# A change to a kernel

A Trainium2 kernel in raw Bass. Each change is traced through the code before it is run; then its result is given, and at the end why.

## The inputs

The reference program's inputs, by name, type and shape:

~~~text
x: float32 [2048, 128]
adj: float32 [2048, 2048]
L0_gnn_W_proj: float32 [128, 128]
L0_gnn_b_proj: float32 [128]
L0_gnn_W_gcn: float32 [128, 128]
L0_gnn_b_gcn: float32 [128]
L0_ffn_Wg: float32 [128, 8]
L0_ffn_bg: float32 [8]
L0_ffn_bias: float32 [8]
L0_ffn_W1: float32 [8, 128, 256]
L0_ffn_b1: float32 [8, 256]
L0_ffn_W2: float32 [8, 256, 128]
L0_ffn_b2: float32 [8, 128]
L1_gnn_w: float32 [128, 128]
L1_ffn_ln1_w: float32 [128]
L1_ffn_ln2_w: float32 [128]
L1_ffn_wq: float32 [128, 128]
L1_ffn_wk: float32 [64, 128]
L1_ffn_wv: float32 [64, 128]
L1_ffn_wo: float32 [128, 128]
L1_ffn_router_w: float32 [8, 128]
L1_ffn_w1: float32 [8, 341, 128]
L1_ffn_w2: float32 [8, 128, 341]
L1_ffn_w3: float32 [8, 341, 128]
~~~

## The kernel

This version passes the check below. Parts that the changes do not touch are left out, as marked.

~~~python
from contextlib import ExitStack
import concourse.bass as bass
from concourse import mybir
F32 = mybir.dt.float32
F16 = mybir.dt.float16
BF16 = mybir.dt.bfloat16
I32 = mybir.dt.int32
ALU = mybir.AluOpType
ACT = mybir.ActivationFunctionType
AX_X = mybir.AxisListType.X
P = 128
T = 2048
D = 128
NT = T // P
CW = 512
NC = T // CW
TPC = CW // P
NEG = -1e30
TOP = 350
LIMIT = TOP
EPS_LN = 1e-5
EPS_RMS = 1e-6
E0 = 8
H0 = 256
K0 = H0 // P
E1 = 8
H1 = 341
KS1 = [(0, 128), (128, 128), (256, 85)]
NH = 4
NKV = 2
HD = 32
SX = 32.0
SW = 256.0
SH = 8.0
SQ = 8.0
class Chain:
    def __init__(self, eng, sem):
        self.eng, self.sem, self.done, self.here = eng, sem, 0, 0
        self.base = 0
    def __call__(self, ins):
        ins.then_inc(self.sem, 1)
        self.here += 1
        self.eng.wait_ge(self.sem, self.base + self.here)
    def turn(self, i, per):
        if self.here:
            self.done += self.here
            self.here = 0
        self.base = i * per + self.done
    def turn_ends(self, per):
        assert self.here == per, (self.here, per)
        self.here = 0
    def loop_ends(self, turns, per):
        self.done += turns * per
        self.base = self.done
def program(nc, x_in, adj_t, adj_in, w_proj, b_proj, w_gcn, b_gcn, f0_wg, f0_bg, f0_bias, f0_w1, f0_b1,
            f0_w2, f0_b2, g1_w, ln1, ln2, wq, wk, wv, wo, w_router, f1_w1, f1_w2, f1_w3, cos_t, sin_t, out):
    with ExitStack() as ctx:
        def sb(name, shape, dt=F32):
            return ctx.enter_context(nc.sbuf_tensor(name, shape, dt))
        def sem(name):
            return ctx.enter_context(nc.semaphore(name))
        A = sb("A", [P, NT, T])
        x = sb("x", [P, NT, D])
        xn = sb("xn", [P, NT, D])
        G = sb("G", [P, NT, D])
        R = sb("R", [P, 5 * T])
# ... lines 67 to 78 left out
        bst = sb("bst", [P, NT, 6])
        mv = sb("mv", [P, NT, 2])
        ve = sb("ve", [P, NT])
        rstd = sb("rstd", [P, NT])
        rd = sb("rd", [P, NT])
        dis = sb("dis", [P, NT])
        lg = xT[:, 0:10 * NT * 8].rearrange("p (n t e) -> p n t e", n=10, e=8)
        sm = sb("sm", [P, 12, NT])
        comb = sb("comb", [P, NT, 8])
        cnt = sb("cnt", [P, 4])
        factor = sb("factor", [P, 4])
        st_b1 = sb("st_b1", [P, 2, K0])
        b1 = sb("b1", [P, 2, K0])
        b1s = sb("b1s", [P, 2, K0])
        flag = sb("flag", [1, 1], I32)
        FB = 3
        fbuf = R[:, 0:FB * T].rearrange("p (b t) -> p b t", b=FB)
        mbuf = R[:, FB * T:(FB + 1) * T].bitcast(BF16).rearrange("p (b t) -> p b t", b=2)
        h2T = R[:, 4 * T:5 * T]
        deg_rows = h2T[:, 0:CW]
        a_row, f_row, e_row, c_row = (R[:, n * T:(n + 1) * T] for n in range(4))
        rT = xT[:, 0:2 * CW].rearrange("p (b t) -> p b t", b=2)
        gen = xT[:, 2 * CW:2 * CW + 8]
        thr, bit, cand, ge = (gen[:, n:n + 1].bitcast(I32) for n in range(4))
        thr_f, cand_f, cnt_f, need_f = gen[:, 0:1], gen[:, 2:3], gen[:, 4:5], gen[:, 5:6]
        st_w1 = R[:, 0:512].rearrange("p (s h) -> p s h", s=2)
        st_w2 = R[:, 512:1024].rearrange("p (s k d) -> p s k d", s=2, k=K0)
        w1h = R[:, 1024:1280].bitcast(F16).rearrange("p (s h) -> p s h", s=2)
        w1l = R[:, 1280:1536].bitcast(F16).rearrange("p (s h) -> p s h", s=2)
        w2h = R[:, 1536:1792].bitcast(F16).rearrange("p (s k d) -> p s k d", s=2, k=K0)
        w2l = R[:, 1792:2048].bitcast(F16).rearrange("p (s k d) -> p s k d", s=2, k=K0)
# ... lines 110 to 123 left out
        cos_sb = R[:, 2 * T:3 * T]
        sin_sb = R[:, 3 * T:4 * T]
# ... lines 126 to 129 left out
        WQ, WQR, WK, WKR, WV, WR = 0, 128, 256, 320, 384, 448
        o += 456
        A16 = A[:, :, :].bitcast(F16)
        KQ = 3 * HD
        def slot(c, j, n=1):
            return A[:, j:j + n, CW * c:CW * c + CW]
        def half(c, j, k):
            return A16[:, j, 2 * CW * c + CW * k:2 * CW * c + CW * k + CW]
        def queries(c, h):
            return half(c, h // 2, h % 2)
        def keys(c, kv):
            return half(c, 2, kv)
        def values(t, kv):
            o = CW * (t // TPC) + NKV * HD * (t % TPC) + HD * kv
            return A[:, 3, o:o + HD]
        def q16(c, part):
            return half(c, 4, part)
        def k16(c, part):
            return half(c, 5, part)[0:NKV * HD]
# ... lines 149 to 172 left out
        def g_hi(b, k):
            n = 3 * b + k
            return half(3, 6 + n // 2, n % 2)
        def g_lo(b, k):
            n = 3 * b + k
            return half(3, n // 2, n % 2)
        xT16 = xT[:, :].bitcast(F16)
        lg1 = R[:, 2 * T:2 * T + 10 * NT * 8].rearrange("p (n t e) -> p n t e", n=10, e=8)
        th, tl = xT16[:, 0:T], xT16[:, T:2 * T]
        ps = ctx.enter_context(nc.psum_tensor("ps", [P, 8, CW], F32))
        s_x = [sem(f"x_chunk{g}_loaded") for g in range(NC)]
        s_first = sem("first_operands_loaded")
        s_small = sem("small_loaded")
        s_A = [sem(f"adj_tile_{j}_loaded") for j in range(NT)]
        s_const = sem("constants_made")
        s_cpool = sem("pool_steps")
        s_dve = sem("vector_steps")
        s_acts = sem("scalar_steps")
        s_var = sem("variance_ready")
        s_rstd = sem("rstd_ready")
        s_xn = sem("rows_normalised")
        s_tr = sem("rows_transposed")
        s_pre_ev = sem("transposed_copied")
        s_h2p = sem("h2_product")
        s_h2 = sem("h2_ready")
        s_gp = sem("g_product")
        s_G = sem("g_ready")
        s_sq = sem("square_ready")
        s_F = sem("filtered_ready")
        s_mask = sem("mask_ready")
        s_cntp = sem("tile_counted")
        s_aggp = sem("tile_aggregated")
# ... lines 205 to 231 left out
        s_add0 = sem("expert0_added")
# ... lines 233 to 238 left out
        s_out = sem("output_stored")
# ... lines 240 to 254 left out
        s_attw = sem("attention_weights_loaded")
# ... lines 256 to 297 left out
        s_add1 = sem("expert1_added")
        steps = [(c, j) for c in range(NC) for j in [*range(TPC * c + TPC - 1, TPC * c - 1, -1), *range(TPC * c)]]
        def first_step(c, j):
            return j == TPC * c + TPC - 1
        def last_step(c, j):
            return j == (TPC * c - 1 if c else 0)
        def max_units(c):
            return [("max", t, h, b) for t in range(TPC * c, TPC * c + TPC) for h in range(NH) for b in range(c + 1)]
        def neg_units(c):
            return [("neg", c, h) for h in range(NH)]
        def filled_by_pe(what):
            return what[0] in ("max", "neg", "out", "tr", "logit", "w", "t", "qa", "qb", "ka", "kb", "v")
        before = {(0, 0): [("w", 3)],
                  (0, 1): [("v", 2), ("qa", 2), ("qb", 2), ("qsum", 2)],
                  (0, 2): [("qlow", 2), ("ka", 2), ("kb", 2), ("ksum", 2)],
                  (0, 3): [("klow", 2)],
                  (1, 0): [("qa", 3), ("qb", 3), ("qsum", 3)],
                  (1, 1): [("qlow", 3), ("ka", 3), ("kb", 3), ("ksum", 3)],
# ... lines 316 to 342 left out
        TAIL_BANK = 7
        EARLY, LATE = slice(0, NT - TPC), slice(NT - TPC, NT)
        def unit_bank(what):
            return TAIL_BANK if what[0] in ("out", "tr", "logit") and what[1] == NC - 1 else 4 + unit_no[what] % 2
        H_BANKS = (0, 1, 6, 7)
        ROUTE_STEPS = 23
# ... lines 349 to 355 left out
        def many_entries(eng):
            eng.wait_ge(s_flag, 1)
            return eng.If(eng.value_load(flag[0:1, 0:1], min_val=0, max_val=1) > 0)
        def pick(chain, dve, n, L, lg):
            eq, key, km = lg[:, 1], lg[:, 2], sm[:, 5]
            value, hot = sm[:, n], lg[:, 3 + n]
            bc = lambda v: v.unsqueeze(2).broadcast_to([P, NT, 8])
            chain(dve.reduce_max(value, L, AX_X))
            chain(dve.tensor_tensor(eq, L, bc(value), ALU.is_equal))
            chain(dve.tensor_tensor(key, eq, rev[:, :, :], ALU.mult))
            chain(dve.reduce_max(km, key, AX_X))
            chain(dve.tensor_tensor(hot, key, bc(km), ALU.is_equal))
            if n == 0:
                chain(dve.scalar_tensor_tensor(out=lg[:, 5], in0=hot, scalar=NEG, in1=L, op0=ALU.mult, op1=ALU.add))
        def combine_weights(chain, eng, w1, w2, lg):
            bc = lambda v: v.unsqueeze(2).broadcast_to([P, NT, 8])
            chain(eng.tensor_tensor(lg[:, 6], lg[:, 3], bc(w1), ALU.mult))
            chain(eng.tensor_tensor(lg[:, 7], lg[:, 4], bc(w2), ALU.mult))
            return eng.tensor_tensor(comb[:, :, :], lg[:, 6], lg[:, 7], ALU.add)
        @block.sync
        def _(sp):
            for g in range(NC):
                w = slice(TPC * g, TPC * g + TPC)
                sp.dma_start(x[:, w, :], x_in[:, w, :]).then_inc(s_x[g], 16)
            for j in range(NT):
                sp.dma_start(A[:, j, :], adj_t[j]).then_inc(s_A[j], 16)
            def load_expert0(s, e):
                sp.dma_start(st_w1[:, s, :], f0_w1[bass.ds(e, 1), :, :].rearrange("a p h -> (a p) h")).then_inc(s_ld0[s], 16)
                sp.dma_start(st_w2[:, s, :, :], f0_w2[bass.ds(e, 1), :, :, :].rearrange("a p k d -> (a p) k d")).then_inc(s_ld0[s], 16)
                sp.dma_start(st_b1[:, s, :], f0_b1[bass.ds(e, 1), :, :].rearrange("a p k -> (a p) k")).then_inc(s_ld0[s], 16)
            with many_entries(sp):
                sp.dma_start(a_row, adj_in[0]).then_inc(g_load, 16)
                with sp.Fori(1, NT) as i:
                    sp.wait_ge(g_sq, i)
                    sp.dma_start(a_row, adj_in[bass.ds(i, 1), :, :].rearrange("a p t -> (a p) t")).then_inc(g_load, 16)
                sp.wait_ge(g_mm, 4 * NT + 2)
            sp.wait_ge(s_aggp, NT)
            sp.wait_ge(s_cntp, NT)
            load_expert0(0, 0)
            load_expert0(1, 1)
            sp.wait_ge(s_w00, 2)
            with sp.Fori(1, E0 // 2) as i:
                for s in range(2):
                    sp.wait_ge(s_w2, 2 * i + s - 1)
                    load_expert0(s, 2 * i + s)
            sp.wait_ge(s_add0, E0 * NC + 2)
            for dst, src in ((cos_sb, cos_t), (sin_sb, sin_t)):
                for h in range(NH):
                    sp.dma_start(dst[HD * h:HD * h + HD, :], src).then_inc(s_attw, 16)
            for dst, src in ((wq32, wq), (wk32, wk), (wv32, wv), (wo32, wo), (wr32, w_router)):
                sp.dma_start(dst, src).then_inc(s_attw, 16)
            def load_expert1(s, e):
                sp.dma_start(v13[:, s, 0, :], f1_w1[bass.ds(e, 1), :, :].rearrange("a p h -> (a p) h")).then_inc(s_ld1[s], 16)
                sp.dma_start(v13[:, s, 1, :], f1_w3[bass.ds(e, 1), :, :].rearrange("a p h -> (a p) h")).then_inc(s_ld1[s], 16)
                sp.dma_start(v2[:, s, 0:2, :], f1_w2[bass.ds(e, 1), 0:2 * P, :].rearrange("a (k p) d -> (a p) k d", p=P)
                             ).then_inc(s_ld1[s], 16)
                sp.dma_start(v2[0:KS1[2][1], s, 2, :], f1_w2[bass.ds(e, 1), 2 * P:H1, :].rearrange("a p d -> (a p) d")
                             ).then_inc(s_ld1[s], 16)
            for c in range(NC):
                for done, src, dst, heads, order in ((s_qlo, q16, queries, NH, (0, 1, 0)), (s_klo, k16, keys, NKV, (0, 0, 1))):
                    sp.wait_ge(done, c + 1)
                    for n, part in enumerate(order):
                        for h in range(heads):
                            sp.dma_start(dst(c, h)[HD * n:HD * n + HD], src(c, part)[HD * h:HD * h + HD]
                                         ).then_inc(s_stack[c], 16)
            sp.wait_ge(s_tail, 1)
            load_expert1(0, 0)
            load_expert1(1, 1)
            with sp.Fori(1, E1 // 2) as i:
                for s in range(2):
                    sp.wait_ge(s_w22, 2 * i + s)
                    load_expert1(s, 2 * i + s)
            for g in range(NC):
                sp.wait_ge(s_add1, (E1 - 1) * NC + g + 1 + 2)
                sp.dma_start(out[:, TPC * g:TPC * g + TPC, :], x[:, TPC * g:TPC * g + TPC, :]).then_inc(s_out, 16)
            sp.wait_ge(s_out, 16 * NC)
        @block.gpsimd
        def _(pool):
            chain = Chain(pool, s_cpool)
            pool.memset(neg_half[:, :], -0.5)
            pool.memset(ones[:, :], 1.0)
            for n, v in enumerate((SW, 1.0, SH)):
                pool.memset(factor[:, n:n + 1], v)
            pool.memset(ones_b[:, :], 1.0)
            chain(pool.memset(ident[:, :], 0.0))
            pool.affine_select(out=ident[:, :], in_=ident[:, :], compare_op=ALU.not_equal, fill=1.0, base=0,
                               pattern=[[-1, P]], channel_multiplier=1).then_inc(s_const, 1)
            pool.iota(rev[:, :, :], pattern=[[0, NT], [-1, 8]], base=8, channel_multiplier=0,
                      allow_small_or_imprecise_dtypes=True).then_inc(s_const, 1)
            def inverse_root(n, g):
                pool.wait_ge(s_var, n)
                pool.tensor_tensor(rstd[:, TPC * g:TPC * g + TPC], ve[:, TPC * g:TPC * g + TPC],
                                   neg_half[:, 0:TPC], ALU.pow).then_inc(s_rstd, 1)
            for g in range(NC):
                inverse_root(g + 1, g)
            for g in range(NC):
                inverse_root(NC + g + 1, g)
            def times(out, v, n):
                f = factor[:, n:n + 1]
                if len(v.shape) == 3:
                    f = f.unsqueeze(2)
                return pool.tensor_tensor(out, v, f.broadcast_to(list(v.shape)), ALU.mult)
            flat0 = lambda v, s: v[:, s].rearrange("p k d -> p (k d)")
            def split_expert0(s, count, free):
                pool.wait_ge(s_ld0[s], 48 * count)
                times(st_w1[:, s], st_w1[:, s], 0)
                chain(times(flat0(st_w2, s), flat0(st_w2, s), 0))
                if free is not None:
                    pool.wait_ge(s_y0, free)
                chain(times(w1h[:, s], st_w1[:, s], 1))
                times(b1[:, s, :], st_b1[:, s, :], 1)
                times(b1s[:, s, :], st_b1[:, s, :], 2)
                pool.tensor_tensor(w1l[:, s], st_w1[:, s], w1h[:, s], ALU.subtract).then_inc(s_w1s, 1)
                chain(times(flat0(w2h, s), flat0(st_w2, s), 1))
                pool.tensor_tensor(w2l[:, s], st_w2[:, s], w2h[:, s], ALU.subtract).then_inc(s_w2, 1)
            split_expert0(1, 1, None)
            with pool.Fori(1, E0 // 2) as i:
                chain.turn(i - 1, 6)
                for s in range(2):
                    split_expert0(s, i + 1, (2 * i + s - 1) * NC + 4)
                chain.turn_ends(6)
            chain.loop_ends(E0 // 2 - 1, 6)
            pool.wait_ge(s_degv, 1)
            pool.tensor_tensor(dis[:, :], sm[:, 11, :], neg_half[:, :], ALU.pow).then_inc(s_dis, 1)
            pool.wait_ge(s_dis, 1)
            chain(pool.memset(mask_ts[:, :], 0.0))
            chain(pool.memset(mask_st[:, :], 0.0))
            chain(pool.affine_select(out=mask_ts[:, :], in_=mask_ts[:, :], compare_op=ALU.is_ge, fill=NEG, base=0,
                                     pattern=[[-1, P]], channel_multiplier=1))
            chain(pool.affine_select(out=mask_st[:, :], in_=mask_st[:, :], compare_op=ALU.is_ge, fill=NEG, base=0,
                                     pattern=[[1, P]], channel_multiplier=-1))
            chain(pool.tensor_copy(ident_b[:, :], ident[:, :]))
            pool.tensor_copy(ident_h[:, :], ident[:, :]).then_inc(s_mc, 1)
            pool.wait_ge(s_mc, 1)
            for g in range(NC):
                w = slice(TPC * g, TPC * g + TPC)
                pool.wait_ge(s_var, 2 * NC + g + 1)
                chain(pool.tensor_tensor(rstd[:, w], ve[:, w], neg_half[:, 0:TPC], ALU.pow))
# ... lines 494 to 510 left out
            def split_expert1(s, count, free):
                pool.wait_ge(s_ld1[s], 64 * count)
                times(v13[:, s], v13[:, s], 3)
                chain(times(flat0(v2, s), flat0(v2, s), 0))
                if free is not None:
                    pool.wait_ge(s_y1, free)
                chain(times(v13h[:, s], v13[:, s], 1))
                pool.tensor_tensor(v13l[:, s], v13[:, s], v13h[:, s], ALU.subtract).then_inc(s_w13, 1)
                chain(times(flat0(v2h, s), flat0(v2, s), 1))
                pool.tensor_tensor(v2l[:, s], v2[:, s], v2h[:, s], ALU.subtract).then_inc(s_w22, 1)
            split_expert1(0, 1, None)
            split_expert1(1, 1, None)
            for g in range(NC):
                w = slice(TPC * g, TPC * g + TPC)
                pool.wait_ge(s_ms, g + 1)
                pool.tensor_tensor(rd[:, w], ve[:, w], neg_half[:, 0:TPC], ALU.pow).then_inc(s_r2, 1)
            with pool.Fori(1, E1 // 2) as i:
                chain.turn(i - 1, 6)
                for s in range(2):
                    split_expert1(s, i + 1, (2 * i + s - 1) * NC + 4)
                chain.turn_ends(6)
            chain.loop_ends(E1 // 2 - 1, 6)
        @block.scalar
        def _(act):
            for dst, src in first:
                act.dma_start(dst, src).then_inc(s_first, 16)
            for dst, src in small:
                act.dma_start(dst, src).then_inc(s_small, 16)
            act.wait_ge(s_first, 16 * len(first))
            for g in range(NC):
                act.wait_ge(s_h2p, g + 1)
                act.activation(h2T[:, CW * g:CW * g + CW], ps[:, 4 + g, :], ACT.Tanh, bias=cols[:, 0:1]).then_inc(s_h2, 1)
            for j in range(NT):
                act.wait_ge(s_sq, j + 1)
                act.activation(fbuf[:, j % FB, :], fbuf[:, j % FB, :], ACT.Tanh).then_inc(s_F, 1)
            def features(done):
                for g in range(NC):
                    act.activation(xT[:, CW * g:CW * g + CW], ps[:, g, :], ACT.Relu, bias=cols[:, 1:2]).then_inc(done, 1)
# ... lines 549 to 561 left out
            def high_parts(n):
                g = n % NC
                act.wait_ge(s_tr, NC + n + 1)
                act.activation(xh[:, CW * g:CW * g + CW], ps[:, n % 2 + 6, :], ACT.Copy, scale=SX).then_inc(s_xhi, 1)
# ... lines 566 to 570 left out
            def relu(i, gg, k):
                s, u = gg // NC, gg * K0 + k
                act.wait_ge(s_h0, 8 * K0 * i + u + 1)
                act.wait_ge(s_hlo, 8 * K0 * i + u + 1)
                act.wait_ge(s_y0, 8 * i + gg + 1)
                act.activation(h32[:, u % 4, :], ps[:, H_BANKS[u % 4], :], ACT.Relu, bias=b1[:, s, k:k + 1],
                               scale=1.0 / (SX * SW))
                act.activation(hh_hi[:, gg % 4, k, :], ps[:, H_BANKS[u % 4], :], ACT.Relu, bias=b1s[:, s, k:k + 1],
                               scale=SH / (SX * SW)).then_inc(s_relu, 1)
            def bias2_copy(half):
                act.wait_ge(s_cT, half + 1)
                act.activation(combT[:, 2 * CW * half:2 * CW * half + 2 * CW], ps[0:8, 4:6, :], ACT.Copy).then_inc(s_cTc, 1)
# ... lines 583 to 597 left out
            def aggregate_copy(c):
                act.wait_ge(s_agg1, c + 1)
                if c >= 2:
                    act.wait_ge(s_z, c - 1)
                act.activation(hagg[:, c % 2, :], ps[:, c % 2, :], ACT.Copy).then_inc(s_hagg, 1)
            def elu_exp(c):
                act.wait_ge(s_zn, c + 1)
                act.activation(ez[:, c % 2, :], ez[:, c % 2, :], ACT.Exp).then_inc(s_ez, 1)
            def high1(c):
                act.wait_ge(s_tr1, c + 1)
                act.activation(th[:, CW * c:CW * c + CW], ps[:, 3, :], ACT.Copy, scale=SX).then_inc(s_thi, 1)
            def high_queries(c):
                act.wait_ge(s_qr, c + 1)
                act.activation(q16(c, 0), rope[:, 2, :], ACT.Copy).then_inc(s_qhi, 1)
            def values_and_high_keys(c):
                act.wait_ge(s_vp, c + 1)
                act.activation(A[:, 3, CW * c:CW * c + TPC * NKV * HD], ps[:, 3, 0:TPC * NKV * HD],
                               ACT.Copy, scale=1.0 / (SX * SW)).then_inc(s_V, 1)
                high_keys(c)
            def high_keys(c):
                act.wait_ge(s_kr, c + 1)
                act.activation(k16(c, 0), rope[0:NKV * HD, 5, :], ACT.Copy).then_inc(s_khi, 1)
            aggregate_copy(0)
            elu_exp(0)
# ... lines 622 to 632 left out
            def high_of_rows(c):
                act.wait_ge(s_rm, unit_no[("tr", c)] + 1)
                act.activation(th[:, CW * c:CW * c + CW], ps[:, unit_bank(("tr", c)), :], ACT.Copy, scale=SX).then_inc(s_thi, 1)
            def router_exp(n, w):
                act.wait_ge(s_route, n * ROUTE_STEPS + 2)
                act.activation(lg1[:, 2, w], lg1[:, 1, w], ACT.Exp).then_inc(s_re, 1)
            for n, (c, j) in enumerate(steps):
                t0 = max(0, P * (j - TPC * c))
                for pair in range(2):
# ... lines 642 to 644 left out
                    act.activation(Pb[:, n % 2, 2 * pair:2 * pair + 2, t0:CW], ps[:, 2 * pair:2 * pair + 2, t0:CW], ACT.Exp,
                                   scale=1.0 / (SQ * SQ * float(HD) ** 0.5)).then_inc(s_p, 1)
                for what in units_at[(c, j)]:
                    if what[0] == "tr":
# ... lines 649 to 666 left out
            def silu(i, u):
                k = u % 3
                r = KS1[k][1]
                act.wait_ge(s_h1, 24 * i + u + 1)
                act.wait_ge(s_hh, 24 * i + u + 1)
                act.activation(silu_sb[0:r, k, :], ps[0:r, k, :], ACT.Silu, scale=1.0 / (SX * SW)).then_inc(s_silu, 1)
            def high_hidden(i, u):
                gg, k = u // 3, u % 3
                r = KS1[k][1]
                act.wait_ge(s_hh, 24 * i + u + 1 + 3)
                act.wait_ge(s_y1, 8 * i + gg + 1)
                act.activation(g_hi(gg % 4, k)[0:r], g32[0:r, u % 6, :], ACT.Copy).then_inc(s_ghi, 1)
# ... lines 679 to 692 left out
        def _(pe):
            def transpose_rows(g, bank):
                for q in range(TPC):
                    last = pe.transpose(ps[:, bank, P * q:P * q + P], xn[:, TPC * g + q, :], ident[:, :])
                last.then_inc(s_tr, 1)
            pe.wait_ge(s_const, 1)
            for g in range(NC):
                pe.wait_ge(s_xn, g + 1)
# ... lines 701 to 742 left out
            def degree_sums(j0, j1):
                for j in range(j0, j1):
                    for c in range(NC):
                        last = pe.matmul(ps[32 * c:32 * c + 32, 5, :], ones[:, :], A[:, j, CW * c:CW * c + CW],
                                         start=(j == 0), stop=(j == NT - 1))
                if j1 == NT:
                    last.then_inc(s_degr, 1)
            def degrees():
                pe.wait_ge(s_degrc, 1)
                for q in range(TPC):
                    last = pe.transpose(ps[:, 5, P * q:P * q + P], deg_rows[:, P * q:P * q + P], ident[:, :])
                last.then_inc(s_degc, 1)
# ... lines 755 to 797 left out
            def output(i, gg):
# ... lines 799 to 803 left out
                pe.wait_ge(s_hlo, 8 * K0 * i + (gg + 1) * K0 + 4)
                pe.wait_ge(s_add0, 8 * i + gg + 1)
                for q in range(TPC):
                    n = 0
# ... lines 808 to 813 left out
            def bias2_transpose(half):
                pe.wait_ge(s_comb, 1)
                pe.wait_ge(s_degv, 1)
                if half:
                    pe.wait_ge(s_cTc, 1)
                for t in range(2 * TPC):
                    last = pe.transpose(ps[0:8, 4 + t // TPC, P * (t % TPC):P * (t % TPC) + P], comb[:, 2 * TPC * half + t, :],
                                        ident[:, :])
                last.then_inc(s_cT, 1)
            def bias2_product(half):
                pe.wait_ge(s_cTc, 2)
                if half:
                    pe.wait_ge(s_b2a, 1)
                for t in range(2 * TPC):
                    tt = 2 * TPC * half + t
                    last = pe.matmul(ps[:, 4 + t // TPC, P * (t % TPC):P * (t % TPC) + P], combT[:, P * tt:P * tt + P],
                                     b2_sb[:, :], start=True, stop=True)
                last.then_inc(s_b2, 1)
# ... lines 832 to 871 left out
            def times_w(c):
                pe.wait_ge(s_hagg, c + 1)
                if c:
                    pe.wait_ge(s_x3, c)
                for q in range(TPC):
                    last = pe.matmul(ps[:, 2, P * q:P * q + P], hagg[:, c % 2, P * q:P * q + P], wmat[:, 2, :],
                                     start=True, stop=True)
                last.then_inc(s_z, 1)
            def transposed_rows(c):
                pe.wait_ge(s_hn, c + 1)
                if c:
                    pe.wait_ge(s_V, c)
                for q in range(TPC):
                    last = pe.transpose(ps[:, 3, P * q:P * q + P], frow[:, c % 2, P * q:P * q + P], ident[:, :])
                last.then_inc(s_tr1, 1)
            def product3(dst, w0, w1, g):
                for n, (b, a) in enumerate(((0, th), (0, tl), (1, th))):
                    last = pe.matmul(dst, watt[:, b, w0:w1], a[:, CW * g:CW * g + CW], start=(n == 0), stop=(n == 2))
                return last
            def query_products(c):
                if c == 0:
                    pe.wait_ge(s_attws, 1)
                else:
                    pe.wait_ge(s_kr, c)
                pe.wait_ge(s_tlo, c + 1)
                product3(ps[:, 6, :], WQ, WQR, c)
                product3(ps[:, 7, :], WQR, WK, c).then_inc(s_qp, 1)
            def value_products(bank, c):
                for q in range(TPC):
                    t = TPC * c + q
                    for n, (a, b) in enumerate(((th, 0), (tl, 0), (th, 1))):
                        last = pe.matmul(bank[:, NKV * HD * q:NKV * HD * (q + 1)], a[:, P * t:P * t + P],
                                         watt[:, b, WV:WR], start=(n == 0), stop=(n == 2))
                return last
            COLUMNS = {"qa": (WQ, WQR), "qb": (WQR, WK), "ka": (WK, WKR), "kb": (WKR, WV)}
            def key_value_products(c):
                value_products(ps[:, 3, :], c).then_inc(s_vp, 1)
                pe.wait_ge(s_qr, c + 1)
                product3(ps[0:NKV * HD, 6, :], WK, WKR, c)
                product3(ps[0:NKV * HD, 7, :], WKR, WV, c).then_inc(s_kp, 1)
            early = max_units(0) + neg_units(0)
            assert len(early) == 20
            def unit(what):
# ... lines 915 to 917 left out
                if what[0] == "max":
                    _, t, h, b = what
                    if (t % TPC, h, b) == (0, 0, 0):
                        pe.wait_ge(s_stack[t // TPC], 16 * 3 * (NH + NKV))
                    diagonal = b == t // TPC
                    width = P * (t % TPC + 1) if diagonal else CW
# ... lines 924 to 977 left out
            def scores(n, h):
# ... lines 979 to 982 left out
                if first_step(c, j):
                    pe.wait_ge(s_rmf, unit_no[("neg", c, NH - 1)] + 1)
                    pe.wait_ge(s_mc, c + 2)
                if n and h % 2 == 0:
# ... lines 987 to 1032 left out
            def hidden1(i, gg):
                s, g = gg // NC, gg % NC
                if g == 0:
                    pe.wait_ge(s_w13, 2 * i + s + 1)
                for k, (k0, r) in enumerate(KS1):
                    u = 3 * gg + k
                    for m, (free, ready) in enumerate(((s_silu, s_h1), (s_hh, s_h3))):
                        pe.wait_ge(free, 24 * i + u + 1)
                        for n, (w, a) in enumerate(((v13h, th), (v13h, tl), (v13l, th))):
                            last = pe.matmul(ps[0:r, 3 * m + k, :], w[:, s, m, k0:k0 + r], a[:, CW * g:CW * g + CW],
                                             start=(n == 0), stop=(n == 2))
                        last.then_inc(ready, 1)
            def output1(i, gg):
# ... lines 1046 to 1048 left out
                pe.wait_ge(s_glo, 24 * i + 3 * (gg + 1) + 6)
                pe.wait_ge(s_add1, 8 * i + gg + 1)
                for q in range(TPC):
                    n = 0
# ... lines 1053 to 1077 left out
        def _(dve):
            chain = Chain(dve, s_dve)
            def rows(v, g):
                return v[:, TPC * g:TPC * g + TPC, :].rearrange("p a d -> p (a d)")
            def statistics(g, src):
                for t in range(TPC * g, TPC * g + TPC):
                    last = dve.bn_stats(bst[:, t, :], src[:, t, :])
                chain(last)
                for t in range(TPC * g, TPC * g + TPC):
                    last = dve.bn_aggr(mv[:, t, :], bst[:, t, :])
                chain(last)
                dve.tensor_scalar(ve[:, TPC * g:TPC * g + TPC], mv[:, TPC * g:TPC * g + TPC, 1], EPS_LN, None,
                                  ALU.add).then_inc(s_var, 1)
            def normalise(n, g, src, dst):
                dve.wait_ge(s_rstd, n)
                for t in range(TPC * g, TPC * g + TPC):
                    last = dve.tensor_scalar(dst[:, t, :], src[:, t, :], mv[:, t, 0:1], rstd[:, t:t + 1], ALU.subtract, ALU.mult)
                last.then_inc(s_xn, 1)
# ... lines 1096 to 1103 left out
            def square(j):
                dve.wait_ge(s_A[j], 16)
                if j >= FB:
                    dve.wait_ge(s_aggp, j - FB + 1)
                    dve.wait_ge(s_mask, j - FB + 1)
                dve.scalar_tensor_tensor(out=fbuf[:, j % FB, :], in0=A[:, j, :], scalar=0.0, in1=A[:, j, :],
                                         op0=ALU.max, op1=ALU.mult).then_inc(s_sq, 1)
            def mask(j):
                dve.wait_ge(s_F, j + 1)
                if j >= 2:
                    dve.wait_ge(s_cntp, j - 1)
                dve.tensor_scalar(mbuf[:, j % 2, :], fbuf[:, j % FB, :], 0.0, None, ALU.is_gt).then_inc(s_mask, 1)
            square(0)
            for g in range(NC):
# ... lines 1118 to 1126 left out
            chain(dve.reduce_max(cnt[0:1, 1:2], ps[0:1, 6, 0:P], AX_X))
            dve.tensor_scalar(flag[:, :], cnt[0:1, 1:2], float(LIMIT), None, ALU.is_gt).then_inc(s_flag, 1)
            with many_entries(dve):
                W = 8
                B = 5
                step = Chain(dve, s_gen)
                dve.wait_ge(s_feat, NC)
                with dve.Fori(0, NT) as i:
# ... lines 1135 to 1141 left out
                    with dve.Fori(0, 31) as b:
                        step.base = i * (W + 31 * B) + b * B
                        dve.wait_ge(s_gen, step.base + step.here)
                        step(dve.tensor_tensor(cand, thr, bit, ALU.bitwise_or))
                        step(dve.tensor_scalar(c_row, f_row, cand_f, 0.0, ALU.is_ge, ALU.add, accum_out=cnt_f))
# ... lines 1147 to 1164 left out
                dve.tensor_tensor(x[:, TPC * g:TPC * g + TPC, :].rearrange("p a d -> p (a d)"), ps[:, 6 + g % 2, :],
                                  x[:, TPC * g:TPC * g + TPC, :].rearrange("p a d -> p (a d)"), ALU.add).then_inc(s_x1, 1)
                dve.wait_ge(s_x1, g + 1)
                statistics(g, x)
                if g:
                    normalise(NC + g, g - 1, x, xn)
            normalise(2 * NC, NC - 1, x, xn)
            def low_parts(n):
                g = n % NC
                dve.wait_ge(s_xhi, n + 1)
                dve.scalar_tensor_tensor(out=xl[:, CW * g:CW * g + CW], in0=ps[:, n % 2 + 6, :], scalar=SX,
                                         in1=xh[:, CW * g:CW * g + CW], op0=ALU.mult, op1=ALU.subtract).then_inc(s_xlo, 1)
            def split(hi, lo, src, scale):
                chain(dve.tensor_scalar(hi, src, scale, None, ALU.mult))
                return dve.scalar_tensor_tensor(out=lo, in0=src, scalar=scale, in1=hi, op0=ALU.mult, op1=ALU.subtract)
            dve.wait_ge(s_small, 16 * len(small))
            split(wg16[:, 0, :], wg16[:, 1, :], wg32[:, :], SW).then_inc(s_wg, 1)
            for g in range(NC):
                low_parts(g)
            dve.wait_ge(s_ld0[0], 48)
            dve.tensor_copy(b1[:, 0, :], st_b1[:, 0, :])
            dve.tensor_scalar(b1s[:, 0, :], st_b1[:, 0, :], SH, None, ALU.mult).then_inc(s_b1s, 1)
            split(w1h[:, 0], w1l[:, 0], st_w1[:, 0], SW).then_inc(s_w00, 1)
            split(w2h[:, 0], w2l[:, 0], st_w2[:, 0], SW).then_inc(s_w00, 1)
            dve.wait_ge(s_gate, 1)
            chain(dve.tensor_tensor(lg[:, 8, 0, :], gbias[:, 0, :], gbias[:, 1, :], ALU.add))
            dve.scalar_tensor_tensor(out=lg[:, 0], in0=ps[:, 4, 0:8 * NT].rearrange("p (t e) -> p t e", e=8),
                                     scalar=1.0 / (SX * SW), in1=lg[:, 8, 0, :].unsqueeze(1).broadcast_to([P, NT, 8]),
                                     op0=ALU.mult, op1=ALU.add).then_inc(s_logit, 1)
            dve.wait_ge(s_const, 2)
            dve.wait_ge(s_logit, 1)
            pick(chain, dve, 0, lg[:, 0], lg)
            dve.sem_inc(s_hlo, 4)
            dve.sem_inc(s_add0, 2)
            def low(i, gg):
                for k in range(K0):
                    u = gg * K0 + k
                    dve.wait_ge(s_relu, 8 * K0 * i + u + 1 + 4)
                    dve.wait_ge(s_y0, 8 * i + gg + 1)
                    dve.scalar_tensor_tensor(out=hh_lo[:, gg % 4, k, :], in0=h32[:, u % 4, :], scalar=SH,
                                             in1=hh_hi[:, gg % 4, k, :], op0=ALU.mult, op1=ALU.subtract).then_inc(s_hlo, 1)
            wcol = sm[:, 9:11, :]
            def weight_column(i, gg, w=slice(0, NT)):
                s = gg // NC
                chain(dve.tensor_scalar(wcol[:, s, w], comb[:, w, bass.ds(2 * i + s, 1)].rearrange("p t a -> p (t a)"),
                                        1.0 / (SH * SW), None, ALU.mult))
            def add(i, gg):
                s, g = gg // NC % 2, gg % NC
                dve.wait_ge(s_y0, 8 * i + gg + 1 + 4)
                if not (isinstance(i, int) and 8 * i + gg == 0):
                    dve.wait_ge(s_add0, 8 * i + gg + 2)
                for q in range(TPC):
                    t = TPC * g + q
                    last = dve.scalar_tensor_tensor(out=x[:, t, :], in0=ps[:, 2 + gg % 2, P * q:P * q + P],
                                                    scalar=wcol[:, s, t:t + 1], in1=x[:, t, :], op0=ALU.mult, op1=ALU.add)
                last.then_inc(s_add0, 1)
            def statistics_of_gnn1(g):
                dve.wait_ge(s_add0, (E0 - 1) * NC + g + 1 + 2)
                statistics(g, x)
            def turn(i, first, last):
                for gg in range(2 * NC):
# ... lines 1226 to 1229 left out
                    if first and gg == 1:
# ... lines 1231 to 1237 left out
                        dve.tensor_scalar(sm[:, 11, :].rearrange("p (c q) -> p c q", c=NC),
                                          ps[:, 5, :].rearrange("p (q c r) -> p c q r", q=TPC, c=NC)[:, :, :, 0],
                                          1.0, None, ALU.add).then_inc(s_degv, 1)
                    if gg in (2, 6):
                        weight_column(i, gg - 2)
# ... lines 1243 to 1246 left out
                    if first and gg in (6, 7):
                        half = gg - 6
                        w = slice(2 * TPC * half, 2 * TPC * half + 2 * TPC)
                        dve.wait_ge(s_b2, half + 1)
                        dve.wait_ge(s_add0, gg - 1 + 2)
                        dve.tensor_tensor(x[:, w, :].rearrange("p t d -> p (t d)"), ps[:, 4:6, :].rearrange("p c t -> p (c t)"),
                                          x[:, w, :].rearrange("p t d -> p (t d)"), ALU.add).then_inc(s_b2a, 1)
                        dve.wait_ge(s_b2a, half + 1)
            turn(0, True, False)
            with dve.Fori(1, E0 // 2 - 1) as i:
                chain.turn(i - 1, 2)
                turn(i, False, False)
                chain.turn_ends(2)
            chain.loop_ends(E0 // 2 - 2, 2)
            turn(E0 // 2 - 1, False, True)
            for gg in (2 * NC - 2, 2 * NC - 1):
                add(E0 // 2 - 1, gg)
                statistics_of_gnn1(gg - NC)
            for g in range(NC):
                dve.wait_ge(s_rstd, 2 * NC + g + 1)
                for t in range(TPC * g, TPC * g + TPC):
                    last = dve.tensor_scalar(G[:, t, :], x[:, t, :], mv[:, t, 0:1], rd[:, t:t + 1], ALU.subtract, ALU.mult)
                last.then_inc(s_xn, 1)
            dve.wait_ge(s_attw, 16 * (2 * NH + 5))
            for src, ln, a, b in ((wq32, 2, WQ, WQR), (wk32, 2, WK, WKR), (wv32, 2, WV, WR), (wr32, 3, WR, WR + 8)):
                chain(dve.tensor_scalar(src, src, cols[:, ln:ln + 1], SW, ALU.mult, ALU.mult))
                chain(split(watt[:, 0, a:b], watt[:, 1, a:b], src, 1.0))
            for part in range(2):
                for a, b, n in ((WQ, WQR, NH), (WK, WKR, NKV)):
                    w = HD * n
                    src = watt[:, part, a:a + w].rearrange("p (h s d) -> p h s d", h=n, s=2)
                    dst = watt[:, part, b:b + w].rearrange("p (h s d) -> p h s d", h=n, s=2)
                    dve.tensor_scalar(dst[:, :, 0, :], src[:, :, 1, :], -1.0, None, ALU.mult)
                    last = dve.tensor_copy(dst[:, :, 1, :], src[:, :, 0, :])
            last.then_inc(s_attws, 1)
            def scaled_product(c, bank):
                for q in range(TPC):
                    t = TPC * c + q
                    last = dve.tensor_scalar(zs[:, c % 2, P * q:P * q + P], ps[:, bank, P * q:P * q + P], dis[:, t:t + 1],
                                             None, ALU.mult)
                return last
            def elu(c, scaled=False):
                if not scaled:
                    dve.wait_ge(s_z, c + 1)
                    chain(scaled_product(c, 2))
                dve.tensor_scalar(ez[:, c % 2, :], zs[:, c % 2, :], 0.0, None, ALU.min).then_inc(s_zn, 1)
                chain(dve.scalar_tensor_tensor(out=rows(x, c), in0=zs[:, c % 2, :], scalar=0.0, in1=rows(x, c), op0=ALU.max, op1=ALU.add))
                dve.wait_ge(s_ez, c + 1)
                dve.scalar_tensor_tensor(out=rows(x, c), in0=ez[:, c % 2, :], scalar=-1.0, in1=rows(x, c), op0=ALU.add,
                                         op1=ALU.add).then_inc(s_x3, 1)
            def elu_and_statistics(c):
                elu(c)
                dve.wait_ge(s_x3, c + 1)
                statistics(c, x)
            def layer1_rows(c):
                normalise(3 * NC + c + 1, c, x, xn)
                if c >= 2:
                    dve.wait_ge(s_tr1, c - 1)
                for q in range(TPC):
                    t = TPC * c + q
                    last = dve.tensor_scalar(frow[:, c % 2, P * q:P * q + P], x[:, t, :], mv[:, t, 0:1], rd[:, t:t + 1],
                                             ALU.subtract, ALU.mult)
                last.then_inc(s_hn, 1)
            def low1(c):
                dve.wait_ge(s_thi, c + 1)
                dve.scalar_tensor_tensor(out=tl[:, CW * c:CW * c + CW], in0=ps[:, 3, :], scalar=SX,
                                         in1=th[:, CW * c:CW * c + CW], op0=ALU.mult, op1=ALU.subtract).then_inc(s_tlo, 1)
            def rotate(c, parts, b0, ready, done, high_done, low_done, dst):
                dve.wait_ge(ready, c + 1)
                for n, table in enumerate((cos_sb, sin_sb)):
                    last = dve.scalar_tensor_tensor(out=rope[0:parts, b0 + n, :], in0=ps[0:parts, 6 + n, :],
                                                    scalar=SQ / (SX * SW), in1=table[0:parts, CW * c:CW * c + CW],
                                                    op0=ALU.mult, op1=ALU.mult)
                chain(last)
                dve.tensor_tensor(rope[0:parts, b0 + 2, :], rope[0:parts, b0, :], rope[0:parts, b0 + 1, :],
                                  ALU.add).then_inc(done, 1)
                dve.wait_ge(high_done, c + 1)
                dve.tensor_tensor(dst(c, 1), rope[0:parts, b0 + 2, :], dst(c, 0), ALU.subtract).then_inc(low_done, 1)
                dve.wait_ge(low_done, c + 1)
            def rotate_queries(c):
                rotate(c, P, 0, s_qp, s_qr, s_qhi, s_qlo, q16)
            def rotate_keys(c):
                rotate(c, NKV * HD, 3, s_kp, s_kr, s_khi, s_klo, k16)
            def route(step, w, n):
                W = w.stop - w.start
# ... lines 1332 to 1375 left out
            def unit(what):
# ... lines 1377 to 1379 left out
                if what[0] == "max":
# ... lines 1381 to 1384 left out
                    if what == max_units(c)[-1]:
                        dve.wait_ge(s_rmf, n + 1)
                        chain(dve.reduce_max(m32[:, :, :], pm[:, :, :, 0:c + 1], AX_X))
                        dve.tensor_scalar(m16[:, :, :], m32[:, :, :], -1.0 / 16.0, None, ALU.mult).then_inc(s_m, 1)
                        dve.wait_ge(s_m, c + 1)
                elif what[0] == "neg":
# ... lines 1391 to 1448 left out
                elif what[0] in ("qlow", "klow"):
# ... lines 1450 to 1452 left out
                    dve.wait_ge(high_done, c + 1)
                    dve.tensor_tensor(dst(c, 1), rope[0:parts, b0 + 2, :], dst(c, 0), ALU.subtract).then_inc(low_done, 1)
                    dve.wait_ge(low_done, c + 1)
                elif what[0] == "v":
                    c = what[1]
                    dve.tensor_scalar(A[:, 3, CW * c:CW * c + TPC * NKV * HD], ps[:, bank, 0:TPC * NKV * HD],
                                      1.0 / (SX * SW), None, ALU.mult).then_inc(s_rmf, 1)
                elif what[0] == "logit":
                    c = what[1]
                    dve.tensor_scalar(lg1[:, 0, TPC * c:TPC * c + TPC], ps[:, bank, 0:8 * TPC].rearrange("p (t e) -> p t e", e=8),
                                      1.0 / (SX * SW), None, ALU.mult).then_inc(s_rmf, 1)
                elif what == ("choose", 0):
                    for step in (0, 1):
# ... lines 1466 to 1469 left out
            def divide(c):
                dve.wait_ge(s_od, c + 1)
                chain(dve.reciprocal(r_sb, d_sb[c]))
                dve.tensor_tensor(yT[:, c, :], o_sb[c], r_sb, ALU.mult).then_inc(s_yT, 1)
                dve.wait_ge(s_yT, c + 1)
# ... lines 1475 to 1495 left out
            def hidden(i, u):
                k = u % 3
                r = KS1[k][1]
                dve.wait_ge(s_silu, 24 * i + u + 1 + 3)
                dve.wait_ge(s_h3, 24 * i + u + 1)
                dve.wait_ge(s_glo, 24 * i + u + 1)
                dve.scalar_tensor_tensor(out=g32[0:r, u % 6, :], in0=ps[0:r, 3 + k, :], scalar=SH / (SX * SW),
                                         in1=silu_sb[0:r, k, :], op0=ALU.mult, op1=ALU.mult).then_inc(s_hh, 1)
            def low_hidden(i, u):
                gg, k = u // 3, u % 3
                r = KS1[k][1]
                dve.wait_ge(s_ghi, 24 * i + u + 1)
                dve.tensor_tensor(g_lo(gg % 4, k)[0:r], g32[0:r, u % 6, :], g_hi(gg % 4, k)[0:r],
                                  ALU.subtract).then_inc(s_glo, 1)
            def add1(i, gg):
# ... lines 1511 to 1518 left out
                dve.wait_ge(s_y1, 8 * i + gg + 1 + 4)
                dve.wait_ge(s_add1, 8 * i + gg + 2)
                for q in range(TPC):
                    t = TPC * g + q
                    last = dve.scalar_tensor_tensor(out=x[:, t, :], in0=ps[:, 6 + gg % 2, P * q:P * q + P],
                                                    scalar=wcol[:, s, t:t + 1], in1=x[:, t, :], op0=ALU.mult, op1=ALU.add)
                last.then_inc(s_add1, 1)
            AT_UNIT = {2: "out", 3: "rows", 5: "tr", 8: "logit"}
            def turn1(i, first):
# ... lines 1528 to 1550 left out
_NAMES = ["x_in", "adj_t", "adj_in", "w_proj", "b_proj", "w_gcn", "b_gcn", "f0_wg", "f0_bg", "f0_bias", "f0_w1", "f0_b1",
# ... lines 1552 to 1555 left out
    def rows(v):
        return v.reshape(NT, P, -1).transpose(1, 0, 2)
# ... lines 1558 to 1573 left out
def kernel(**inputs):
    import numpy as np
    import concourse.bacc as bacc
    from concourse.bass_utils import run_bass_kernel_spmd
    arrays = lay_out({k: np.asarray(v) for k, v in inputs.items()})
    nc = bacc.Bacc("TRN2", target_bir_lowering=False, num_devices=1)
    args = [nc.dram_tensor(f"in_{n}", arrays[n].shape, mybir.dt.from_np(arrays[n].dtype), kind="ExternalInput").ap()
            for n in _NAMES]
    args.append(nc.dram_tensor("out", (P, NT, D), F32, kind="ExternalOutput").ap())
    program(nc, *args)
    r = run_bass_kernel_spmd(nc, [{f"in_{n}": arrays[n] for n in _NAMES}], core_ids=[0])
    return np.ascontiguousarray(r.results[0]["out"].transpose(1, 0, 2).reshape(T, D))
~~~

## The check

Each version is built for the chip and then run in the instruction-level simulator with its race detector on. The run must end, and the outputs must be finite and agree with the reference within bounds. A version can fail by a data race, a semaphore race, a deadlock, NaN or inf, wrong values, a read of memory that it has not written, or a refusal by the build. The simulator fills memory that was never written with NaN and refuses most reads of bytes that still belong to an earlier tile. The race detector takes semaphore waits and drains, with what follows from them, as order. Queue order serves between TensorE's matmuls and transposes, except in the row-tile case below; on another engine it does not order a compute instruction's write after an earlier compute instruction's read, whatever the distance. It also counts as data races, when nothing orders them, two engines on one PSUM bank and 32-partition quadrant, reads included; two matmuls from different row tiles of one tiling mode into one bank and quadrant; and two Pool instructions in which different Q7 cores both read or both write the same 16 partitions, the cores being counted from each operand's start partition. A wait on an engine's compute instruction covers its earlier compute instructions. Most reads of SBUF or PSUM bytes last written under another tensor's name are refused, padding included.

## Change 1, to the kernel above

~~~diff
--- before.py
+++ after.py
@@ -91,6 +91,8 @@
         b1 = sb("b1", [P, 2, K0])
         b1s = sb("b1s", [P, 2, K0])
         flag = sb("flag", [1, 1], I32)
+        row_at = sb("row_at", [P, NT], I32)
+        head_dim = sb("head_dim", [P, 1], I32)
         FB = 3
         fbuf = R[:, 0:FB * T].rearrange("p (b t) -> p b t", b=FB)
         mbuf = R[:, FB * T:(FB + 1) * T].bitcast(BF16).rearrange("p (b t) -> p b t", b=2)
@@ -186,6 +188,8 @@
         s_A = [sem(f"adj_tile_{j}_loaded") for j in range(NT)]
         s_const = sem("constants_made")
         s_cpool = sem("pool_steps")
+        s_hd = sem("head_dimension_ready")
+        s_tab = sem("rotation_tables_loaded")
         s_dve = sem("vector_steps")
         s_acts = sem("scalar_steps")
         s_var = sem("variance_ready")
@@ -399,9 +403,6 @@
                     sp.wait_ge(s_w2, 2 * i + s - 1)
                     load_expert0(s, 2 * i + s)
             sp.wait_ge(s_add0, E0 * NC + 2)
-            for dst, src in ((cos_sb, cos_t), (sin_sb, sin_t)):
-                for h in range(NH):
-                    sp.dma_start(dst[HD * h:HD * h + HD, :], src).then_inc(s_attw, 16)
             for dst, src in ((wq32, wq), (wk32, wk), (wv32, wv), (wo32, wo), (wr32, w_router)):
                 sp.dma_start(dst, src).then_inc(s_attw, 16)
             def load_expert1(s, e):
@@ -425,10 +426,6 @@
                 for s in range(2):
                     sp.wait_ge(s_w22, 2 * i + s)
                     load_expert1(s, 2 * i + s)
-            for g in range(NC):
-                sp.wait_ge(s_add1, (E1 - 1) * NC + g + 1 + 2)
-                sp.dma_start(out[:, TPC * g:TPC * g + TPC, :], x[:, TPC * g:TPC * g + TPC, :]).then_inc(s_out, 16)
-            sp.wait_ge(s_out, 16 * NC)
         @block.gpsimd
         def _(pool):
             chain = Chain(pool, s_cpool)
@@ -442,6 +439,9 @@
                                pattern=[[-1, P]], channel_multiplier=1).then_inc(s_const, 1)
             pool.iota(rev[:, :, :], pattern=[[0, NT], [-1, 8]], base=8, channel_multiplier=0,
                       allow_small_or_imprecise_dtypes=True).then_inc(s_const, 1)
+            pool.iota(row_at[:, :], pattern=[[1, NT]], base=0, channel_multiplier=NT).then_inc(s_const, 1)
+            pool.iota(head_dim[:, :], pattern=[[0, 1]], base=0, channel_multiplier=1).then_inc(s_const, 1)
+            pool.wait_ge(s_const, 4)
             def inverse_root(n, g):
                 pool.wait_ge(s_var, n)
                 pool.tensor_tensor(rstd[:, TPC * g:TPC * g + TPC], ve[:, TPC * g:TPC * g + TPC],
@@ -475,6 +475,12 @@
                     split_expert0(s, i + 1, (2 * i + s - 1) * NC + 4)
                 chain.turn_ends(6)
             chain.loop_ends(E0 // 2 - 1, 6)
+            pool.wait_ge(s_add0, E0 * NC + 2)
+            pool.wait_ge(s_hd, 1)
+            for dst, src in ((cos_sb, cos_t), (sin_sb, sin_t)):
+                pool.indirect_dma_start(out=dst, out_offset=None, in_=src,
+                                        in_offset=bass.IndirectOffsetOnAxis(ap=head_dim[:, 0:1], axis=0),
+                                        bounds_check=HD - 1).then_inc(s_tab, 16)
             pool.wait_ge(s_degv, 1)
             pool.tensor_tensor(dis[:, :], sm[:, 11, :], neg_half[:, :], ALU.pow).then_inc(s_dis, 1)
             pool.wait_ge(s_dis, 1)
@@ -530,6 +536,13 @@
                     split_expert1(s, i + 1, (2 * i + s - 1) * NC + 4)
                 chain.turn_ends(6)
             chain.loop_ends(E1 // 2 - 1, 6)
+            rows_out = out.rearrange("p t d -> (p t) d")
+            for g in range(NC):
+                pool.wait_ge(s_add1, (E1 - 1) * NC + g + 1 + 2)
+                for t in range(TPC * g, TPC * g + TPC):
+                    pool.indirect_dma_start(out=rows_out, out_offset=bass.IndirectOffsetOnAxis(ap=row_at[:, t:t + 1], axis=0),
+                                            in_=x[:, t, :], in_offset=None, bounds_check=T - 1).then_inc(s_out, 16)
+            pool.wait_ge(s_out, 16 * NT)
         @block.scalar
         def _(act):
             for dst, src in first:
@@ -1177,6 +1190,8 @@
             def split(hi, lo, src, scale):
                 chain(dve.tensor_scalar(hi, src, scale, None, ALU.mult))
                 return dve.scalar_tensor_tensor(out=lo, in0=src, scalar=scale, in1=hi, op0=ALU.mult, op1=ALU.subtract)
+            dve.wait_ge(s_const, 4)
+            dve.tensor_scalar(head_dim[:, :], head_dim[:, :], HD - 1, None, ALU.bitwise_and).then_inc(s_hd, 1)
             dve.wait_ge(s_small, 16 * len(small))
             split(wg16[:, 0, :], wg16[:, 1, :], wg32[:, :], SW).then_inc(s_wg, 1)
             for g in range(NC):
@@ -1267,7 +1282,8 @@
                 for t in range(TPC * g, TPC * g + TPC):
                     last = dve.tensor_scalar(G[:, t, :], x[:, t, :], mv[:, t, 0:1], rd[:, t:t + 1], ALU.subtract, ALU.mult)
                 last.then_inc(s_xn, 1)
-            dve.wait_ge(s_attw, 16 * (2 * NH + 5))
+            dve.wait_ge(s_tab, 32)
+            dve.wait_ge(s_attw, 16 * 5)
             for src, ln, a, b in ((wq32, 2, WQ, WQR), (wk32, 2, WK, WKR), (wv32, 2, WV, WR), (wr32, 3, WR, WR + 8)):
                 chain(dve.tensor_scalar(src, src, cols[:, ln:ln + 1], SW, ALU.mult, ALU.mult))
                 chain(split(watt[:, 0, a:b], watt[:, 1, a:b], src, 1.0))
~~~

### Trace

1. The hunks, in order.
- New SBUF tensors `row_at` [128, 16] and `head_dim` [128, 1], both I32.
- New semaphores `s_hd` and `s_tab`.
- SP loses the eight table loads into `cos_sb` and `sin_sb`, which gave 8 × 16 to `s_attw`.
- SP loses the four output stores, their `s_add1` waits and the final `s_out` wait.
- Pool gains two iotas that increment `s_const`, then `wait_ge(s_const, 4)`.
- Pool gains waits on `s_add0` and `s_hd`, then two indirect gathers into `cos_sb` and `sin_sb` on `s_tab`.
- Pool gains sixteen indirect scatters of `x[:, t, :]` into `out`, and `wait_ge(s_out, 16 * NT)`.
- DVE gains `wait_ge(s_const, 4)` and an in-place `bitwise_and` on `head_dim`, incrementing `s_hd`.
- The DVE wait on `s_attw` becomes `s_tab >= 32` plus `s_attw >= 80`.

2. `s_const`. All increments come from Pool: `affine_select` 1, `rev` 2, `row_at` 3, `head_dim` 4. The old waits `pe.wait_ge(s_const, 1)` and `dve.wait_ge(s_const, 2)` keep their producers, since the new increments come later on the same engine. The new DVE wait for 4 stands before the wait for 2, which is then already met. The value 4 needs all four instructions.

3. `head_dim`. The iota with `pattern=[[0, 1]]` and `channel_multiplier=1` writes p on partition p. DVE reads it after `s_const >= 4` and writes p & 31: partition 0 gives 0, 33 gives 1, 127 gives 31. The Trainium skill ("DVE: scalar operands, raw-bit mode, write accounting and state across instructions") states that AND is exact on the 32-bit lane in raw-bit mode and that an immediate is then a raw pattern; `HD - 1` is the integer 31. Input and output are both I32 in SBUF. The DVE writes just before touch `x`, `bst`, `mv`, `ve` and `xn`, the next is `split` into `wg16`; none shares these bytes. Pool reads the index only after `pool.wait_ge(s_hd, 1)`.

4. Gathered values. The removed loop wrote the whole of `src` into partitions 32h to 32h+31, so `src` has 32 rows of T columns and partition p held row p mod 32. The gather gives partition p the row `head_dim[p]`, the same row, and 31 lies within `bounds_check=HD - 1`. A repeated index on the source side is a broadcast. The layout that `rotate` reads through `table[0:parts, ...]` is unchanged.

5. Is the gather ordered after earlier users of those bytes? `cos_sb` is `R[:, 4096:6144]`, which was `fbuf[:, 2]`, `e_row` and whatever layer-0 buffers the unprinted lines 110 to 123 place there; `sin_sb` is `R[:, 6144:8192]`, once `mbuf` and `c_row`. SP issued its loads after `s_add0 >= E0 * NC + 2` = 34, that is 2 preset plus 32 calls of `add`. Pool now carries the identical wait. The last `add` waits on `s_y0`, which PE raises after `s_hlo`, which follows `s_relu`, so the expert work of all three engines lies before it. SP also held `s_aggp >= 16` and `s_cntp >= 16` itself; Pool inherits them through `s_ld0[s]`, whose DMAs SP issues after those waits. All these views share the name `R`, so no foreign-name read arises.

6. Does the new Pool wait block something that `add` needs? Pool's next printed work is `dis`, behind `s_degv`. In print, `dis` is read by `scaled_product` (after the final `add`), and `s_dis` is waited on by Pool itself. The passing order is checked against SP and PE: the last split finishes with `s_y0 >= (2*3 + 1 - 1) * 4 + 4` = 28, so `dis` was already made only during the last turn. DVE's `wait_ge(s_rstd, 2 * NC + g + 1)`, which needs Pool's block behind `s_var >= 9`, is printed after the two closing `add` calls. `statistics_of_gnn1` only increments `s_var`; it waits on DVE's own `s_add0`. So DVE reaches 34 without Pool's work behind the new wait. The deciding waits inside `turn` and `output`, and lines 494 to 510, are left out; the printed lines show no wait on `s_dis` or `s_mc` ahead of the 32nd `add`.

7. `s_tab` and `s_attw`. Two gathers give 32, five weight loads give 80; each wait asks for the full total, so no partial count can meet it. A search of the printed lines finds no other wait on `s_attw`; `wo32` is not in DVE's loop, so an unprinted reader exists, and the removed count matters only if that reader waits on `s_attw` with the old 208. PE's `s_attws` and every later DVE instruction follow the changed wait, and that is the only printed gate. `lg1` overwrites `R[:, 4096:5376]` later, after the `s_tab` wait in DVE's stream.

8. Pool neighbours of the gathers. The Trainium skill ("SBUF — State Buffer") says a 2-port DVE op stalls descriptor writing until it ends, a delay and not a hang. The following `tensor_tensor` writes `dis` from `sm` and `neg_half`, disjoint from `head_dim` and `R`. The iotas each write their own tensor from partition 0, and Pool waits for 4 before it goes on.

9. Scatter indices. `row_at[p, t]` = 16p + t, and `"p t d -> (p t) d"` puts `out[p, t]` at row 16p + t. For t = 0 the rows run 0, 16, …, 2032; for t = 7, 7 to 2039; for t = 15, 15 to 2047, equal to the bound `T - 1`. The Trainium skill ("DMA: Bandwidth & Descriptors") demands unique destination indices within one scatter; these are unique within and across all sixteen, and cover 2048 rows once.

10. Scatter order. The waits are the old ones: 28 + g + 3 = 31, 32, 33, 34. Group g's last `add1` raises the count to 31 + g, and later `add1` calls write other tiles of `x`. Do the sixteen unordered scatters race on `out`? Each names `rows_out` as its operand, but the rows written are disjoint by step 9, so no byte has two writers. How the detector sizes an indirect write, the Trainium skill does not say. The final wait 256 equals 16 × 16. Pool arrives after its last split, and nothing follows that others need.

11. Removed waits. The `s_add1` waits and the `s_out` wait moved to Pool. SP now ends on expert loads that Pool awaits through `s_ld1[s] >= 64 * 4`.

12. Space. The growth is 64 + 4 bytes per partition and two semaphores; the total cannot be formed with lines 67 to 78 missing.

13. Weighing. No printed line yields a certain fault. The open risks, in the order met: a build objection to the new operands, a cycle through unprinted waits around `s_add0` or `s_attw`, and a coarse footprint for the scatters. The riskiest new access is the gather into reused `R` bytes, closed by `pool.wait_ge(s_add0, E0 * NC + 2)` and, for readers, `dve.wait_ge(s_tab, 32)`. The version should pass.

Verdict before the run: it passes the check (chance of passing: 66 in 100).

### Result

The version passed the check.

## Why change 1 passed

A near version failed with a data race:

~~~text
RaceCondition: Serialization hazard (Pool instruction with Q7 core 2 writing SBUF partitions 32-47 then Pool instruction with Q7 core 0 writing SBUF partitions 32-47): the earlier instruction is Pool instruction #15 and engine Pool is only synchronized with Pool instructions through #11 when the current instruction issues; two Q7 cores both reading, or both writing, the same 16 SBUF partitions at the same time can corrupt data and hang the Pool engine (seen on trn2 hardware). Make the Pool engine wait for the earlier instruction's completion before it issues the current one.
Earlier instruction:
[cut]
~~~

From that version to this one (the hunks that bear on the fault; 3 others are left out):

~~~diff
--- before.py
+++ after.py
@@ -439,7 +441,5 @@
                       allow_small_or_imprecise_dtypes=True).then_inc(s_const, 1)
             pool.iota(row_at[:, :], pattern=[[1, NT]], base=0, channel_multiplier=NT).then_inc(s_const, 1)
-            for h in range(NH):
-                last = pool.iota(head_dim[HD * h:HD * h + HD, :], pattern=[[0, 1]], base=0, channel_multiplier=1)
-            last.then_inc(s_const, 1)
+            pool.iota(head_dim[:, :], pattern=[[0, 1]], base=0, channel_multiplier=1).then_inc(s_const, 1)
             pool.wait_ge(s_const, 4)
             def inverse_root(n, g):
@@ -1190,4 +1191,6 @@
                 chain(dve.tensor_scalar(hi, src, scale, None, ALU.mult))
                 return dve.scalar_tensor_tensor(out=lo, in0=src, scalar=scale, in1=hi, op0=ALU.mult, op1=ALU.subtract)
+            dve.wait_ge(s_const, 4)
+            dve.tensor_scalar(head_dim[:, :], head_dim[:, :], HD - 1, None, ALU.bitwise_and).then_inc(s_hd, 1)
             dve.wait_ge(s_small, 16 * len(small))
             split(wg16[:, 0, :], wg16[:, 1, :], wg32[:, :], SW).then_inc(s_wg, 1)
~~~

The most fragile place is the making of `head_dim` on Pool. The near version filled it with four iotas, `pool.iota(head_dim[HD * h:HD * h + HD, :], ...)`, starting at partitions 0, 32, 64 and 96, with an increment on the last alone and no wait between them or between the `row_at` iota and the first of them.

The rule comes from the message and the check: Q7 cores are counted from the operand's start partition, and two cores must not write the same 16 partitions without a wait or an explicit drain between. The iota for h = 1 starts at partition 32, so core 0 writes partitions 32-47. An earlier full-width Pool instruction has core 2 on those partitions. That is likely the `row_at` iota, though the message names only Pool instruction #15, with synchronisation through #11. The tensors may differ; the partitions decide.

The passing version uses one `pool.iota(head_dim[:, :], ...)` from partition 0, so each core keeps the partitions it has in the neighbouring instructions. The modulo moves to DVE: `dve.wait_ge(s_const, 4)`, then `bitwise_and` with `HD - 1`, which gives p mod 32. The passing kernel's `rev` iota and `affine_select` also stand without a wait between them, protected by the same start partition 0.

The message reports the hazard as seen on trn2 hardware. Neither version was run on a chip.

The trace in hindsight. Step 8 decided it: the iotas start "from partition 0", which is what the near version lacked, though the step did not name the Q7 core rule. Steps 3 and 9 fixed the indices.

Step 5 rested partly on left-out buffers, step 6 on `turn` and `output`, step 7 on unprinted waits on `s_attw`, and step 10 left the detector's footprint for scatters open. The result settles these for the simulator: no build refusal, no cycle, no race on `out`. Step 13 named the gather as the riskiest access; the fault that a run showed lay in the iotas.

To carry over. When a change adds Pool compute instructions, check each operand's start partition: one that starts at 32 puts core 0 on partitions that core 2 serves in a full-width neighbour, and where both read or both write them it needs a wait or an explicit drain behind the earlier instruction even when the tensors differ.
